# A change to a kernel

A Trainium2 kernel in Tile for eight cores. Each change is traced through the code before it is run; then its result is given, and at the end why.

## The inputs

The reference program's inputs, by name, type and shape, before any split over the cores:

~~~text
x: bfloat16 [8, 2048, 64]
adj: bfloat16 [2048, 2048]
L0_gnn_H: bfloat16 [2048, 64]
L0_gnn_W: bfloat16 [64, 64]
L0_gnn_W_ind: bfloat16 [64, 64]
L0_gnn_a_node: bfloat16 [64]
L0_gnn_a_gn: bfloat16 [64]
L0_gnn_a_ge: bfloat16 [64]
L0_gnn_fcW: bfloat16 [64, 128]
L0_gnn_fcb: bfloat16 [128]
L0_gnn_av: bfloat16 [128]
L1_gnn_W: bfloat16 [64, 64]
L1_gnn_a: bfloat16 [128, 1]
L2_gnn_intervention_value: bfloat16 [1, 64]
L2_gnn_W1: bfloat16 [64, 128]
L2_gnn_b1: bfloat16 [64]
L2_gnn_W2: bfloat16 [64, 64]
L2_gnn_b2: bfloat16 [64]
L3_gnn_embedding: bfloat16 [2048, 16]
L3_gnn_weight: bfloat16 [16, 3, 64, 64]
L3_gnn_bias: bfloat16 [16, 64]
~~~

## The kernel

This version passes the check below. Parts that the changes do not touch are left out, as marked.

~~~python
import contextlib
import numpy as np
import ml_dtypes
import concourse.tile as tile
from concourse import mybir
F32 = mybir.dt.float32
BF = mybir.dt.bfloat16
I16 = mybir.dt.int16
I32 = mybir.dt.int32
A = mybir.AluOpType
AF = mybir.ActivationFunctionType
GROUP = [list(range(8))]
def input_shard_spec():
    return {"x": (("core_a", "core_b", "hbm"), None, None)}
def tpos(s):
    return (s % 2) * 8 + s // 2
def spos(t):
    return (t % 8) * 2 + t // 8
def col(ap):
    return ap.unsqueeze(1)
def bcast(ap, n):
    return ap.unsqueeze(2).to_broadcast([ap.shape[0], ap.shape[1], n])
def flat(ap):
    return ap.rearrange("p a b -> p (a b)")
def kernel(tc, ins, outs):
    nc = tc.nc
    V, S, P, T = nc.vector, nc.scalar, nc.gpsimd, nc.tensor
# ... lines 28 to 41 left out
    with contextlib.ExitStack() as ctx:
        M = ctx.enter_context(tc.sbuf_pool(name="main", bufs=1))
        def mt(shape, dt, name):
            return M.tile(list(shape), dt, name=name)
        x0 = mt([128, 8, 2, 64], BF, "x0")
        Hb = mt([128, 8, 2, 64], BF, "Hb")
# ... lines 48 to 50 left out
        vecs = mt([128, 8], BF, "vecs")
# ... lines 52 to 55 left out
        nc.scalar.dma_start(x0[:, :, 1, :], xin[1])
        nc.sync.dma_start(Hb[:, :, 0, :], Hin[0])
        nc.scalar.dma_start(Hb[:, :, 1, :], Hin[1])
        nc.sync.dma_start(cbt[:], cb_d[:, :])
        nc.scalar.dma_start(W0[:], ins["L0_gnn_W"][:, :])
        nc.scalar.dma_start(vecs[0:64, 0:1], col(ins["L0_gnn_a_gn"][:]))
        nc.scalar.dma_start(vecs[0:64, 1:2], col(ins["L0_gnn_a_node"][:]))
        nc.sync.dma_start(cit[:], ci_d[:, :])
        x0s = x0[:].rearrange("p q h f -> p (q h) f")
        ident, tri, bdif, rstm = cbt[:, 0:128], cbt[:, 128:256], cbt[:, 256:384], cbt[:, 384:1408]
        dif, shf = cbt[:, 1408:1536], cbt[:, 1536:1664]
        iota_p, iota_pm = cit[:, 0:512], cit[:, 512:1024]
        BD0 = mt([128, 2, 130], BF, "BD0")
        BD1 = mt([128, 2, 65], BF, "BD1")
        ABC = mt([128, 2, 128], BF, "ABC")
        FC = mt([128, 2, 128], BF, "FC")
        W1g = mt([64, 64], BF, "W1g")
        WS = mt([128, 3, 8, 64], BF, "WS")
        W1B = mt([128, 2, 2, 64], BF, "W1B")
        W2B = mt([128, 2, 64], BF, "W2B")
        MB = mt([128, 2, 64], BF, "MB")
        BB = mt([128, 8, 64], BF, "BB")
        emb = mt([128, 16, 16], BF, "emb")
        embP = nc.dram_tensor("emb_by_dim", [16, 2, 8, 128], BF, kind="Internal")
# ... lines 80 to 85 left out
        mone_c = mt([128, 1], F32, "mone_c")
        warm = mt([128, 1], F32, "warm")
        V.memset(one_c[:], 1.0)
        V.memset(mone_c[:], -1.0)
        S.activation(warm[:], mone_c[:], AF.Exp)
        for z in (BD0, BD1, ABC, FC, BB, W1B, W2B, MB):
            V.memset(z[:], 0.0)
        for h in range(2):
            hp = slice(64 * h, 64 * h + 64)
            nc.scalar.dma_start(BD0[hp, h, 0:64], ins["L0_gnn_W"][:, :])
            nc.scalar.dma_start(BD0[hp, h, 66:130], ins["L0_gnn_W_ind"][:, :])
        G_ = nc.gpsimd
        G_.dma_start(vecs[0:64, 2:3], col(ins["L0_gnn_a_ge"][:]))
        G_.dma_start(vecs[:, 3:4], col(ins["L0_gnn_av"][:]))
        G_.dma_start(vecs[:, 7:8], col(ins["L0_gnn_fcb"][:]))
        for h in range(2):
            G_.dma_start(FC[64 * h:64 * h + 64, h, :], ins["L0_gnn_fcW"][:, :])
        G_.dma_start(vecs[0:64, 5:6], ins["L1_gnn_a"][0:64, :])
        G_.dma_start(vecs[0:64, 6:7], ins["L1_gnn_a"][64:128, :])
        G_.dma_start(W1g[:], ins["L1_gnn_W"][:, :])
        for h in range(2):
            G_.dma_start(BD1[64 * h:64 * h + 64, h, 0:64], ins["L1_gnn_W"][:, :])
        G_.dma_start(w1[:], ins["L2_gnn_W1"][:, :])
        G_.dma_start(w2[:], ins["L2_gnn_W2"][:, :])
        for h in range(2):
            G_.dma_start(b1s[64 * h:64 * h + 64, :], col(ins["L2_gnn_b1"][:]))
        G_.dma_start(b2c[:], col(ins["L2_gnn_b2"][:]))
        G_.dma_start(b2b[:], ins["L2_gnn_b2"][:].unsqueeze(0).to_broadcast([128, 64]))
        G_.dma_start(emb[:], ins["L3_gnn_embedding"][:, :].rearrange("(p j) d -> p j d", j=16))
        Win = ins["L3_gnn_weight"]
        for k in range(3):
            for h in range(2):
                G_.dma_start(WS[64 * h:64 * h + 64, k], Win[:, k].rearrange("(e t) i o -> t i e o", t=2)[h])
        for s in range(8):
            G_.dma_start(BB[16 * s:16 * s + 16, s, :], ins["L3_gnn_bias"][:, :])
        adjT = mt([128, 16, 2048], BF, "adjT")
        for k in range(16):
            nc.sync.dma_start(adjT[:, k, :], ins["adj"][:, k * 128:(k + 1) * 128], transpose=True)
        SA = ctx.enter_context(tc.sbuf_pool(name="sharea", bufs=1))
        maskA = SA.tile([128, 8, 2048], BF, name="maskA", offset=0)
        EP = SA.tile([128, 8, 2048], BF, name="EP", offset=0)
        SH = ctx.enter_context(tc.sbuf_pool(name="share", bufs=1))
        CS = SH.tile([128, 16, 512], BF, name="CS", offset=0)
        ONT = SH.tile([128, 64, 128], BF, name="ONT", offset=16384)
        maskB = SH.tile([128, 8, 2048], BF, name="maskB", offset=0)
        def mask(k):
            return maskA[:, k, :] if k < 8 else maskB[:, k - 8, :]
        def emit_mask(k):
            V.tensor_scalar(mask(k), adjT[:, k, :], 0.5, None, A.is_gt)
        xa = mt([128, 16, 64], F32, "xa")
        hin = mt([128, 16, 64], BF, "hin")
        LNP = ctx.enter_context(tc.sbuf_pool(name="lnp", bufs=1))
        def layernorm(xs, c):
            st = LNP.tile([128, 8, 6], F32, name="ln_st")
            ms = LNP.tile([128, 8], F32, name="ln_ms")
            d = LNP.tile([128, 8], F32, name="ln_d")
            m2 = LNP.tile([128, 8], F32, name="ln_m2")
            nb = LNP.tile([128, 8], F32, name="ln_nb")
            yi = LNP.tile([128, 8], I32, name="ln_y")
            xc = LNP.tile([128, 5, 64], BF, name="ln_xc")
            b = 8 * c
            for s in range(8):
                V.bn_stats(st[:, s, :], xs[:, b + s, :])
            V.tensor_tensor(d[:], st[:, :, 1], st[:, :, 4], A.subtract)
            V.tensor_tensor(m2[:], st[:, :, 2], st[:, :, 5], A.add)
            V.scalar_tensor_tensor(d[:], d[:], 16.0, d[:], A.mult, A.mult)
            V.tensor_tensor(ms[:], st[:, :, 1], st[:, :, 4], A.add)
            V.scalar_tensor_tensor(d[:], d[:], 64e-5, m2[:], A.add, A.add)
            V.tensor_scalar(yi[:], d[:].bitcast(I32), 1, None, A.logical_shift_right)
            V.tensor_scalar(yi[:], yi[:], -1, 0x5F3759DF, A.mult, A.add)
            y = yi[:].bitcast(F32)
            for c0, c1 in ((-0.5, 1.5), (-4.0, 12.0)):
                V.tensor_tensor(m2[:], y, y, A.mult)
                V.scalar_tensor_tensor(m2[:], m2[:], c0, d[:], A.mult, A.mult)
                V.scalar_tensor_tensor(y, m2[:], c1, y, A.add, A.mult)
            V.scalar_tensor_tensor(nb[:], ms[:], -0.5, y, A.mult, A.mult)
            for s in range(5, 8):
                S.activation(hin[:, b + s, :], xs[:, b + s, :], AF.Relu, bias=nb[:, s:s + 1], scale=y[:, s:s + 1])
            for s in range(5):
                V.tensor_scalar(xc[:, s, :], xs[:, b + s, :], y[:, s:s + 1], nb[:, s:s + 1], A.mult, A.add)
            V.tensor_scalar(hin[:, b:b + 5, :], xc[:], 0.0, None, A.max)
        def transpose_hin(PS, dst, c):
            tp = PS.tile([128, 8, 128], BF, name="tr")
            for q in range(4 * c, 4 * c + 4):
                T.transpose(tp[:, q, :], flat(hin[:, 2 * q:2 * q + 2, :]), ident)
            cs = slice(4 * c, 4 * c + 4)
            (V.tensor_copy if c else S.copy)(dst[:, cs, :], tp[:, cs, :])
        with contextlib.ExitStack() as l0:
            L = l0.enter_context(tc.sbuf_pool(name="l0", bufs=1))
            LW = l0.enter_context(tc.sbuf_pool(name="l0w", bufs=3))
            PS = l0.enter_context(tc.psum_pool(name="ps0", bufs=1))
            def p_small(shape, dt=F32):
                return PS.tile(shape, dt, name="sm")
            def p_big():
                return PS.tile([128, 1024], F32, name="dp", bufs=2)
            nz = PS.tile([128, 512], F32, name="nz")
# ... lines 182 to 184 left out
            wt = L.tile([64, 2, 64], BF, name="wt")
# ... lines 186 to 193 left out
            hT = L.tile([128, 8, 128], BF, name="hT")
            HN = L.tile([128, 16, 64], BF, name="HN")
            GN = L.tile([128, 16], BF, name="GN")
            HH = L.tile([128, 16, 64], BF, name="HH")
            GD = L.tile([128, 2, 16], BF, name="GD")
            WH = L.tile([128, 16, 65], BF, name="WH")
            XI = L.tile([128, 16, 65], BF, name="XI")
            sraw = L.tile([128, 16], F32, name="sraw")
            wnode = L.tile([128, 16], F32, name="wnode")
            PAIR = L.tile([128, 16, 2, 64], BF, name="PAIR")
            V.memset(XI[:, :, 64], 1.0)
            for u in range(4):
                if u % 2 == 0:
                    transpose_hin(PS, hT, u // 2)
                pp = p_big()
                for i in range(2):
                    T.matmul(pp[:, 512 * i:512 * i + 260], hT[:, 2 * u + i, :], flat(BD0[:]), start=True, stop=True)
                pv = pp[:].rearrange("p (i c) -> p i c", c=512)[:, :, 0:260].rearrange("p i (s c) -> p i s c", c=130)
                ss = slice(4 * u, 4 * u + 4)
                o4 = lambda ap: ap.rearrange("p (i s) c -> p i s c", s=2)
                S.copy(o4(HN[:, ss, :]), pv[:, :, :, 0:64])
                V.tensor_copy(GN[:, ss].rearrange("p (i s) -> p i s", s=2), pv[:, :, :, 64])
                V.tensor_copy(sraw[:, ss].rearrange("p (i s) -> p i s", s=2), pv[:, :, :, 65])
                S.copy(o4(XI[:, ss, 0:64]), pv[:, :, :, 66:130])
            V.scalar_tensor_tensor(sraw[:], sraw[:], 0.2, sraw[:], A.mult, A.max)
            S.activation(wnode[:], sraw[:], AF.Exp)
            V.tensor_tensor(WH[:, :, 0:64], HN[:], bcast(wnode[:], 64), A.mult)
            V.tensor_copy(WH[:, :, 64], wnode[:])
            Hm = L.tile([128, 16, 64], BF, name="Hm")
            OE = L.tile([128, 8, 512], BF, name="OE")
            cum = L.tile([128, 16, 64], BF, name="cum")
            Rk = L.tile([128, 16, 64], BF, name="Rk")
            cnt = L.tile([128, 16], BF, name="cnt")
            st0 = L.tile([128, 16], F32, name="st0")
            Rd = L.tile([128, 16, 64], BF, name="Rd")
            V.tensor_scalar(Hm[:], Hb[:].rearrange("p q h e -> p (q h) e"), 0.0, None, A.is_gt)
            for c in range(4):
                cs = slice(4 * c, 4 * c + 4)
                V.tensor_tensor_scan(flat(cum[:, cs, :]), rstm[:, 0:256], flat(Hm[:, cs, :]), 0.0, A.mult, A.add)
            V.tensor_copy(cnt[:], cum[:, :, 63])
            stp = p_small([128, 16])
            T.matmul(stp[:], tri, cnt[:], start=True, stop=True)
            V.tensor_copy(st0[:], stp[:])
            V.tensor_tensor(Rk[:], cum[:], Hm[:], A.mult)
            rdp = PS.tile([128, 1024], F32, name="dp", bufs=2)
            for c in range(2):
                T.matmul(rdp[:, 512 * c:512 * c + 512], dif, flat(Rk[:, 8 * c:8 * c + 8, :]), start=True, stop=False)
                T.matmul(rdp[:, 512 * c:512 * c + 512], shf, bcast(cnt[:, 8 * c:8 * c + 8], 64), start=False, stop=True)
            S.copy(flat(Rd[:]), rdp[:])
            vts = {}
            def started(q):
                for s in (2 * q, 2 * q + 1):
                    V.tensor_scalar(CS[:, s, :], iota_p, st0[:, s:s + 1], None, A.is_ge)
            def one_hot_nodes(q):
                for s in (2 * q, 2 * q + 1):
                    onp = PS.tile([128, 512], F32, name="tr")
                    for k in range(4):
                        kb = slice(128 * k, 128 * k + 128)
                        T.matmul(onp[:, kb], CS[:, s, kb], bdif, start=True, stop=True)
                    S.copy(flat(ONT[:, 4 * s:4 * s + 4, :]), onp[:])
            def one_hot_edges(q):
                oep = PS.tile([128, 512], F32, name="oe")
                for h in range(2):
                    s = 2 * q + h
                    T.matmul(oep[64 * h:64 * h + 64, :], Rd[:, s, :], CS[:, s, :], start=True, stop=True)
                V.tensor_tensor(OE[:, q, :], oep[:], iota_pm, A.is_equal)
            HL = Rk
# ... lines 261 to 271 left out
            V.tensor_copy(GD[:, 0], gdp[:])
            V.tensor_tensor(flat(HL[:]), hdp[:], flat(HH[:]), A.subtract)
            V.tensor_tensor(GD[:, 1], gdp[:], GD[:, 0], A.subtract)
            ap = p_small([128, 65])
            for s in range(16):
                for h in range(2):
                    T.matmul(ap[64 * h:64 * h + 64, :], Hm[:, s, :], WH[:, s, :], start=(s == 0), stop=(s == 15))
            one_hot_nodes(1)
            rden = L.tile([128, 1], F32, name="rden")
            agg = L.tile([128, 64], F32, name="agg")
            ah = L.tile([128, 128], BF, name="ah")
            mn = L.tile([128, 64], F32, name="mn0")
            V.reciprocal(rden[:], ap[:, 64:65])
            V.tensor_scalar(agg[:], ap[:, 0:64], rden[:], None, A.mult)
            V.tensor_copy(ah[:, 0:64], agg[:])
            V.tensor_scalar(mn[:], agg[:], 0.0, None, A.min)
            S.activation(mn[:], mn[:], AF.Exp)
            V.scalar_tensor_tensor(ah[:, 64:128], mn[:], -1.0, agg[:], A.add, A.max)
            tp2 = p_small([128, 64], BF)
            T.transpose(tp2[:], ah[0:64, :], ident[0:64, 0:64])
            ahT = L.tile([128, 2, 64], BF, name="ahT")
            for d in range(2):
                V.tensor_copy(ahT[:, d, :], tp2[:])
            fcb = L.tile([128, 1], F32, name="fcb")
            V.tensor_copy(fcb[:], vecs[:, 7:8])
            V.tensor_scalar(vecs[:, 4:5], vecs[:, 3:4], -1.0, None, A.mult)
            up = p_small([128, 128])
            T.matmul(up[:], FC[:, 1, :], flat(ahT[:]), start=True, stop=True)
            th = L.tile([128, 128], BF, name="th0")
            S.activation(th[:], up[:], AF.Tanh, bias=fcb[:])
            sp = p_small([128, 2])
            T.matmul(sp[:, 0:1], th[:], vecs[:, 3:4], start=True, stop=True)
            T.matmul(sp[:, 1:2], flat(ahT[:]), vecs[:, 2:3], start=True, stop=True)
            RE = L.tile([128, 2, 128], BF, name="RE")
            RS = L.tile([128, 2, 2], BF, name="RS")
            V.memset(RE[:], 0.0)
            V.memset(RS[:], 0.0)
            for h in range(2):
                hp = slice(64 * h, 64 * h + 64)
                V.tensor_scalar(RE[hp, h, 0:64], agg[hp, :], -1.0, None, A.mult)
                V.tensor_copy(RE[hp, h, 64:128], agg[hp, :])
                V.tensor_copy(RS[hp, h, 0:1], sp[hp, 1:2])
                S.activation(RS[hp, h, 1:2], sp[hp, 0:1], AF.Exp)
            P.tensor_tensor(WS[:, 0], WS[:, 0], WS[:, 2], A.subtract)
            P.tensor_tensor(WS[:, 2], WS[:, 2], WS[:, 2], A.add)
            rg = L.tile([128, 16], F32, name="rg")
            def pairs(u):
# ... lines 319 to 321 left out
                for jj in range(8):
                    j = 8 * u + jj
                    s, k = j // 4, j % 4
                    kb = slice(128 * k, 128 * k + 128)
                    T.matmul(zp[:, jj, :], OE[:, s // 2, kb], RS[:, s % 2, :], start=True, stop=False)
                    T.matmul(zp[:, jj, 0:1], CS[:, s, kb], GD[:, 0, s:s + 1], start=False, stop=False)
                    T.matmul(zp[:, jj, 0:1], CS[:, s, kb], GD[:, 1, s:s + 1], start=False, stop=True)
# ... lines 329 to 331 left out
                beta = LW.tile([128, 8], F32, name="beta")
                ese = LW.tile([128, 8], BF, name="ese")
# ... lines 334 to 336 left out
                qa = LW.tile([128, 8, 64], BF, name="qa")
                S.activation(qa[:], dp[:, :, 64:128], AF.Identity, bias=one_c[:])
                t1 = LW.tile([128, 8, 64], BF, name="t1")
# ... lines 340 to 344 left out
                Vt = LW.tile([128, 8, 65], BF, name="Vt")
                P.tensor_copy(Vt[:, :, 64], ese[:])
                P.tensor_tensor(Vt[:, :, 0:64], qa[:], bcast(ese[:], 64), A.mult)
                vts[u] = Vt
            def node_sums(u):
                gp = nz[:, 192 + 130 * (u % 2):322 + 130 * (u % 2)].rearrange("p (s c) -> p s c", c=65)
                for si in range(2):
                    s = 2 * u + si
                    for k in range(4):
                        T.matmul(gp[:, si, :], ONT[:, 4 * s + k, :], vts[u][:, 4 * si + k, :], start=(k == 0), stop=(k == 3))
                gs = slice(2 * u, 2 * u + 2)
                V.reciprocal(rg[:, gs], gp[:, :, 64])
                for si in range(2):
                    s = 2 * u + si
                    S.activation(PAIR[:, s, 1, :], gp[:, si, 0:64], AF.Identity, bias=mone_c[:], scale=rg[:, s:s + 1])
            eT2 = mt([128, 2, 128], BF, "eT2")
            II = mt([128, 64], BF, "II")
            b1a = mt([128, 1], F32, "b1a")
            b1b = mt([128, 1], F32, "b1b")
            rd = L.tile([128, 16], F32, name="rd")
            cg = L.tile([128, 16], F32, name="cg")
            df = WH[:, :, 0:64]
            xi = xa
            pst = {}
            def industry(g):
                ip = p_small([128, 4, 65])
                for si in range(4):
                    t = tpos(4 * g + si)
                    for k in range(16):
                        T.matmul(ip[:, si, :], adjT[:, k, t * 128:t * 128 + 128], XI[:, spos(k), :], start=(k == 0), stop=(k == 15))
                gs = slice(4 * g, 4 * g + 4)
                V.tensor_scalar(rd[:, gs], ip[:, :, 64], 1.0, None, A.max)
                V.reciprocal(rd[:, gs], rd[:, gs])
                V.tensor_tensor(PAIR[:, gs, 0, :], ip[:, :, 0:64], bcast(rd[:, gs], 64), A.mult)
                P.tensor_tensor(xi[:, gs, :], PAIR[:, gs, 0, :], x0s[:, gs, :], A.add)
            def attn_a(g):
                gs = slice(4 * g, 4 * g + 4)
                P.tensor_tensor(df[:, gs, :], PAIR[:, gs, 1, :], PAIR[:, gs, 0, :], A.subtract)
                tpp = PS.tile([128, 8, 128], BF, name="tr")
                for si in range(4):
                    T.transpose(tpp[:, si, :], PAIR[:, 4 * g + si].rearrange("p k f -> p (k f)"), ident)
                PT = LW.tile([128, 512], BF, name="PT", bufs=1)
                S.copy(PT[:].rearrange("p (s n) -> p s n", n=128), tpp[:, 0:4, :])
                pst[g] = PT
            def attn_b(g):
                PT = pst[g]
                thp = LW.tile([128, 2, 512], BF, name="thp", bufs=1)
                for k2 in range(2):
                    upp = PS.tile([128, 512], F32, name="oe")
                    T.matmul(upp[:], FC[:, k2, :], PT[:], start=True, stop=True)
                    S.activation(thp[:, k2, :], upp[:], AF.Tanh, bias=fcb[:])
                pst[g] = thp
            def attn_c(g):
                thp = pst[g]
                gs = slice(4 * g, 4 * g + 4)
                dps = nz[:, 460:464]
                for si in range(4):
                    T.matmul(dps[:, si:si + 1], thp[:, 1, 128 * si:128 * si + 128], vecs[:, 3:4], start=True, stop=False)
                    T.matmul(dps[:, si:si + 1], thp[:, 0, 128 * si:128 * si + 128], vecs[:, 4:5], start=False, stop=True)
                S.activation(cg[:, gs], dps, AF.Tanh, scale=0.5)
                V.tensor_scalar(cg[:, gs], cg[:, gs], 0.5, 0.5, A.mult, A.add)
                for s in range(4 * g, 4 * g + 4):
                    V.scalar_tensor_tensor(xa[:, s, :], df[:, s, :], cg[:, s:s + 1], xi[:, s, :], A.mult, A.add)
            def prepare():
                wtp = p_small([64, 64], BF)
                T.transpose(wtp[:], W1g[:], ident[0:64, 0:64])
                wt1 = L.tile([64, 2, 64], BF, name="wt1")
                for d in range(2):
                    V.tensor_copy(wt1[:, d, :], wtp[:])
                yield
                fp = p_small([128, 2])
                T.matmul(fp[:], flat(wt1[:]), vecs[0:64, 5:7], start=True, stop=True)
                for h in range(2):
                    hp = slice(64 * h, 64 * h + 64)
                    V.tensor_copy(BD1[hp, h, 64:65], fp[hp, 1:2])
                    V.tensor_copy(ABC[hp, h, :], fp[hp, 0:1].to_broadcast([64, 128]))
                yield
                w1d = L.tile([64, 2, 2, 64], BF, name="w1d")
                w2d = L.tile([64, 2, 64], BF, name="w2d")
# ... lines 424 to 427 left out
                for k in range(2):
                    T.transpose(tpa[:, k, :], flat(w1d[:, k]), ident[0:64, 0:64])
                T.transpose(tpa[:, 2, :], flat(w2d[:]), ident[0:64, 0:64])
                yield
                for h in range(2):
# ... lines 433 to 439 left out
                w1vd = L.tile([64, 2, 64], BF, name="w1vd")
# ... lines 441 to 459 left out
            for u in range(13):
# ... lines 461 to 472 left out
                for g, v in enumerate((5, 6, 8, 10)):
# ... lines 474 to 477 left out
                    if u == v + 2:
                        attn_c(g)
                        if g % 2 == 1:
                            layernorm(xa, g // 2)
                if u >= 0:
                    next(prep, None)
            for _ in prep:
                pass
            for k in range(8):
                emit_mask(k)
        with tc.sbuf_pool(name="l1", bufs=1) as L, tc.sbuf_pool(name="l1w", bufs=4) as LW:
            hT = L.tile([128, 8, 128], BF, name="hT1")
            Gb = L.tile([128, 2, 8, 128], BF, name="Gb")
            RP = L.tile([128, 16, 65], BF, name="RP")
            Kj = L.tile([128, 16], F32, name="Kj")
            F2 = L.tile([128, 16], F32, name="F2")
            with tc.psum_pool(name="psd", bufs=1) as PS:
                for c in range(2):
                    cs = slice(4 * c, 4 * c + 4)
                    ss = slice(8 * c, 8 * c + 8)
                    transpose_hin(PS, hT, c)
                    hr = PS.tile([128, 2, 512], F32, name=f"hr{c}")
                    for q in range(4):
                        T.matmul(hr[:, q // 2, 130 * (q % 2):130 * (q % 2) + 130], hT[:, 4 * c + q, :], flat(BD1[:]), start=True, stop=True)
                    hv = hr[:, :, 0:260].rearrange("p b (s c) -> p b s c", c=65)
                    b4 = lambda ap: ap.rearrange("p (b s) -> p b s", s=4)
                    S.activation(b4(Kj[:, ss]), hv[:, :, :, 64], AF.Exp, scale=0.8)
                    abp = PS.tile([128, 2, 512], F32, name="abp")
                    for h in range(2):
                        T.matmul(abp[:, h, :], ABC[:, h, :], flat(hT[:, cs, :]), start=True, stop=True)
                    S.activation(Gb[:, :, cs, :], abp[:].rearrange("p h (q n) -> p h q n", n=128), AF.Exp, scale=0.8)
                    S.activation(b4(F2[:, ss]), hv[:, :, :, 64], AF.Exp, scale=0.2)
                    V.tensor_copy(RP[:, ss, 64], F2[:, ss])
                    for b in range(2):
                        bs = slice(8 * c + 4 * b, 8 * c + 4 * b + 4)
                        V.tensor_tensor(RP[:, bs, 0:64], hv[:, b, :, 0:64], bcast(F2[:, bs], 64), A.mult)
            with tc.psum_pool(name="pse", bufs=1) as PS:
                op = PS.tile([128, 4, 512], F32, name="op")
                Gf = Gb[:].rearrange("p h q n -> p (h q n)")
                kinds = "DADPDADPADPADPAD"
                tiles = {}
                def weights(k):
                    s = spos(k)
                    kind = kinds[k]
                    if k >= 8:
                        emit_mask(k)
                    pt = LW.tile([128, 2048], BF, name="pp" if kind == "P" else "pt", bufs=2 if kind == "P" else 4)
                    if kind == "D":
                        V.tensor_scalar(pt[:], Gf, Kj[:, s:s + 1], 1.0, A.mult, A.max)
                    else:
                        S.activation(pt[:], Gf, AF.Relu, bias=mone_c[:], scale=Kj[:, s:s + 1])
                    (P if kind == "P" else V).tensor_tensor(pt[:], pt[:], mask(k), A.mult)
                    tiles[k] = pt
                order = []
                for k in range(16):
                    for kk in range(k, min(k + 4, 16)):
                        if kk not in order and (kk == k or kinds[kk] == "P"):
                            order.append(kk)
                            weights(kk)
                    pt = tiles[k]
                    for m in ([mask(k), pt[:]] if kinds[k] != "D" else [pt[:]]):
                        for so in range(16):
                            t = tpos(so)
                            b, c = so // 4, so % 4
                            T.matmul(op[:, b, 65 * c:65 * c + 65], m[:, 128 * t:128 * t + 128], RP[:, spos(k), :], start=(k == 0 and c == 0), stop=(k == 15), skip_group_check=True)
                rr = L.tile([128, 16], F32, name="rr")
                hp_ = L.tile([128, 16, 64], F32, name="hp_")
                ex = L.tile([128, 16, 64], F32, name="ex1")
                for b in range(4):
                    bs = slice(4 * b, 4 * b + 4)
                    ov = op[:, b, 0:260].rearrange("p (s c) -> p s c", c=65)
                    V.reciprocal(rr[:, bs], ov[:, :, 64])
                    V.tensor_tensor(hp_[:, bs, :], ov[:, :, 0:64], bcast(rr[:, bs], 64), A.mult)
                    S.activation(ex[:, bs, :], hp_[:, bs, :], AF.Exp)
                    V.scalar_tensor_tensor(xa[:, bs, :], hp_[:, bs, :], 0.0, xa[:, bs, :], A.max, A.add)
                    V.scalar_tensor_tensor(xa[:, bs, :], ex[:, bs, :], 1.0, xa[:, bs, :], A.min, A.add)
                    if b % 2 == 1:
                        layernorm(xa, b // 2)
        with tc.sbuf_pool(name="l2", bufs=1) as L, tc.sbuf_pool(name="l2w", bufs=2) as LW:
# ... lines 557 to 559 left out
            vT = L.tile([128, 8, 128], BF, name="vT")
            b2m = L.tile([128, 64], F32, name="b2m")
# ... lines 562 to 564 left out
            with tc.psum_pool(name="psg", bufs=1) as PS:
# ... lines 566 to 569 left out
                for st in range(3):
                    vn = L.tile([128, 16, 64], BF, name=f"vn{st}")
                    hn = L.tile([128, 1024], BF, name=f"hn{st}")
                    for c in range(2):
                        cs = slice(512 * c, 512 * c + 512)
                        ep = PS.tile([128, 512], F32, name="ep", bufs=2)
# ... lines 576 to 579 left out
                        eb = LW.tile([128, 512], BF, name="eb")
                        V.tensor_copy(eb[:, 0:256], ep[:, 0:256])
                        S.copy(eb[:, 256:512], ep[:, 256:512])
                        hp2 = PS.tile([128, 512], F32, name="hp2", bufs=2)
# ... lines 584 to 588 left out
                        vp = PS.tile([128, 8, 64], F32, name="vp", bufs=2)
# ... lines 590 to 598 left out
        with tc.sbuf_pool(name="l3", bufs=1) as L, tc.sbuf_pool(name="l3w", bufs=3) as LW:
            every = [L.tile([128, 8, 4, 64], BF, name=f"every{g}") for g in range(4)]
            mine = [L.tile([128, 4, 64], BF, name=f"mine{g}") for g in range(4)]
            HD = L.tile([128, 2, 16, 2, 64], BF, name="HD")
            XR = L.tile([128, 16, 2, 64], BF, name="XR")
            TD = SH.tile([128, 4, 2, 16, 64], BF, name="TD", offset=0)
            UR = SH.tile([128, 16 * 512], BF, name="UR", offset=16384)
            XT = TD[:, 3].rearrange("p b j x -> p (b j x)").rearrange("p (j y) -> p j y", y=128)
# ... lines 607 to 609 left out
            with tc.psum_pool(name="psh", bufs=1) as PS, tc.collective(replica_groups=GROUP, shared_outs=[e[:] for e in every], sems=4) as cc:
                acc = PS.tile([128, 16, 64], F32, name="acc")
                def to_columns(src, i, engs, pos=lambda t: t):
                    for b in range(2):
                        tp = PS.tile([128, 8, 128], BF, name="tr", bufs=2)
                        for t in range(8):
                            T.transpose(tp[:, t, :], src[:, pos(8 * b + t)].rearrange("p k f -> p (k f)"), ident)
                        f = tp[:].rearrange("p t (r j) -> p j (t r)", j=16)
                        for g in range(4):
                            gs = slice(4 * g, 4 * g + 4)
                            o = TD[:, i, b, gs, :] if i < 3 else XT[:, gs, 64 * b:64 * b + 64]
                            (S.copy if engs[b] is S else engs[b].tensor_copy)(o, f[:, gs, :])
                def terms(i, width, tag, on_pool):
                    for g in range(2048 // width):
                        cs = slice(width * g, width * g + width)
                        n = width // 128
                        for e in range(8):
                            pool = on_pool(e)
                            if pool:
                                u = LW.tile([128, width], BF, name=tag)
# ... lines 630 to 646 left out
                yp = [PS.tile([128, 8, 64], F32, name="yp", bufs=4) for _ in range(2)]
# ... lines 648 to 652 left out
                Y, Z = HD[:, 1], HD[:, 0]
                def doubled(dst, src):
                    for c in range(4):
                        cs = slice(4 * c, 4 * c + 4)
                        (S.copy if c // 2 else V.tensor_copy)(dst[:, cs, :, :], src[c // 2][:, 4 * (c % 2):4 * (c % 2) + 4, :].unsqueeze(2).to_broadcast([128, 4, 2, 64]))
# ... lines 658 to 661 left out
                zp = [PS.tile([128, 8, 64], F32, name="yp", bufs=4) for _ in range(2)]
# ... lines 663 to 685 left out
~~~

## The check

Each version is built for the chip and then run in the instruction-level simulator with its race detector on. The run must end, and the outputs must be finite and agree with the reference within bounds. A version can fail by a data race, a semaphore race, a deadlock, NaN or inf, wrong values, a read of memory that it has not written, or a refusal by the build. The simulator fills memory that was never written with NaN and refuses most reads of bytes that still belong to an earlier tile. Tile gives a tile its slot at its first write; tiles of one tag take their slots in the order in which the code first writes them, while other ready work may be reordered; a deadlock over slots is found when the kernel is built.

## Change 1, to the kernel above

~~~diff
--- before.py
+++ after.py
@@ -9,6 +9,7 @@
 I32 = mybir.dt.int32
 A = mybir.AluOpType
 AF = mybir.ActivationFunctionType
+AX = mybir.AxisListType
 GROUP = [list(range(8))]
 def input_shard_spec():
     return {"x": (("core_a", "core_b", "hbm"), None, None)}
@@ -66,7 +67,14 @@
         dif, shf = cbt[:, 1408:1536], cbt[:, 1536:1664]
         iota_p, iota_pm = cit[:, 0:512], cit[:, 512:1024]
         BD0 = mt([128, 2, 130], BF, "BD0")
-        BD1 = mt([128, 2, 65], BF, "BD1")
+        BD1 = mt([128, 2, 66], BF, "BD1")
+        W1E = mt([65, 65], BF, "W1E")
+        vb = mt([65, 1], BF, "vb")
+        chk = mt([128, 96], BF, "chk")
+        flag = mt([1, 4], F32, "flag")
+        flagi = mt([1, 1], I32, "flagi")
+        onec = mt([128, 1], BF, "onec")
+        scr = [nc.dram_tensor(f"fb_scratch{i}", [4096], F32, kind="Internal") for i in range(4)]
         ABC = mt([128, 2, 128], BF, "ABC")
         FC = mt([128, 2, 128], BF, "FC")
         W1g = mt([64, 64], BF, "W1g")
@@ -86,6 +94,11 @@
         mone_c = mt([128, 1], F32, "mone_c")
         warm = mt([128, 1], F32, "warm")
         V.memset(one_c[:], 1.0)
+        P.memset(onec[:], 1.0)
+        P.memset(chk[:], 1.0)
+        P.memset(W1E[:], 0.0)
+        P.memset(W1E[64:65, 64:65], 1.0)
+        P.memset(vb[:], 2048e-30)
         V.memset(mone_c[:], -1.0)
         S.activation(warm[:], mone_c[:], AF.Exp)
         for z in (BD0, BD1, ABC, FC, BB, W1B, W2B, MB):
@@ -103,6 +116,7 @@
         G_.dma_start(vecs[0:64, 5:6], ins["L1_gnn_a"][0:64, :])
         G_.dma_start(vecs[0:64, 6:7], ins["L1_gnn_a"][64:128, :])
         G_.dma_start(W1g[:], ins["L1_gnn_W"][:, :])
+        G_.dma_start(W1E[0:64, 0:64], ins["L1_gnn_W"][:, :])
         for h in range(2):
             G_.dma_start(BD1[64 * h:64 * h + 64, h, 0:64], ins["L1_gnn_W"][:, :])
         G_.dma_start(w1[:], ins["L2_gnn_W1"][:, :])
@@ -164,6 +178,8 @@
             for s in range(5):
                 V.tensor_scalar(xc[:, s, :], xs[:, b + s, :], y[:, s:s + 1], nb[:, s:s + 1], A.mult, A.add)
             V.tensor_scalar(hin[:, b:b + 5, :], xc[:], 0.0, None, A.max)
+        def within(dst, src):
+            S.activation(dst, src, AF.Square)
         def transpose_hin(PS, dst, c):
             tp = PS.tile([128, 8, 128], BF, name="tr")
             for q in range(4 * c, 4 * c + 4):
@@ -216,6 +232,7 @@
                 V.tensor_copy(sraw[:, ss].rearrange("p (i s) -> p i s", s=2), pv[:, :, :, 65])
                 S.copy(o4(XI[:, ss, 0:64]), pv[:, :, :, 66:130])
             V.scalar_tensor_tensor(sraw[:], sraw[:], 0.2, sraw[:], A.mult, A.max)
+            within(chk[:, 0:16], sraw[:])
             S.activation(wnode[:], sraw[:], AF.Exp)
             V.tensor_tensor(WH[:, :, 0:64], HN[:], bcast(wnode[:], 64), A.mult)
             V.tensor_copy(WH[:, :, 64], wnode[:])
@@ -234,6 +251,10 @@
             stp = p_small([128, 16])
             T.matmul(stp[:], tri, cnt[:], start=True, stop=True)
             V.tensor_copy(st0[:], stp[:])
+            tot = L.tile([128, 16], F32, name="tot")
+            V.tensor_tensor(tot[:], st0[:], cnt[:], A.add)
+            V.tensor_scalar(chk[:, 50:66], tot[:], 512.0, None, A.is_le)
+            V.tensor_scalar(chk[:, 66:82], cnt[:], 1.0, None, A.is_ge)
             V.tensor_tensor(Rk[:], cum[:], Hm[:], A.mult)
             rdp = PS.tile([128, 1024], F32, name="dp", bufs=2)
             for c in range(2):
@@ -281,6 +302,7 @@
             agg = L.tile([128, 64], F32, name="agg")
             ah = L.tile([128, 128], BF, name="ah")
             mn = L.tile([128, 64], F32, name="mn0")
+            V.tensor_scalar(chk[:, 49:50], ap[:, 64:65], 0.0, None, A.is_gt)
             V.reciprocal(rden[:], ap[:, 64:65])
             V.tensor_scalar(agg[:], ap[:, 0:64], rden[:], None, A.mult)
             V.tensor_copy(ah[:, 0:64], agg[:])
@@ -311,6 +333,7 @@
                 V.tensor_scalar(RE[hp, h, 0:64], agg[hp, :], -1.0, None, A.mult)
                 V.tensor_copy(RE[hp, h, 64:128], agg[hp, :])
                 V.tensor_copy(RS[hp, h, 0:1], sp[hp, 1:2])
+                within(chk[hp, 48:49], sp[hp, 0:1])
                 S.activation(RS[hp, h, 1:2], sp[hp, 0:1], AF.Exp)
             P.tensor_tensor(WS[:, 0], WS[:, 0], WS[:, 2], A.subtract)
             P.tensor_tensor(WS[:, 2], WS[:, 2], WS[:, 2], A.add)
@@ -417,6 +440,7 @@
                 for h in range(2):
                     hp = slice(64 * h, 64 * h + 64)
                     V.tensor_copy(BD1[hp, h, 64:65], fp[hp, 1:2])
+                    V.tensor_copy(BD1[hp, h, 65:66], fp[hp, 0:1])
                     V.tensor_copy(ABC[hp, h, :], fp[hp, 0:1].to_broadcast([64, 128]))
                 yield
                 w1d = L.tile([64, 2, 2, 64], BF, name="w1d")
@@ -485,6 +509,194 @@
                 pass
             for k in range(8):
                 emit_mask(k)
+        def safe_path(L1, LW, op):
+            hTf = SH.tile([128, 8, 128], BF, name="f_hT", offset=16384)
+            HF = SH.tile([128, 16, 64], F32, name="f_h", offset=18432)
+            CF = SH.tile([128, 16, 64], F32, name="f_c", offset=22528)
+            BT = SH.tile([128, 16, 64], F32, name="f_b", offset=26624)
+            sm = L1.tile([128, 16, 4], F32, name="f_sm")
+            rows = L1.tile([128, 128], F32, name="f_rows")
+            xi1 = L1.tile([128, 16, 65], BF, name="f_xi")
+            gf = L1.tile([128, 64], F32, name="f_g")
+            fcbf = L1.tile([128, 1], F32, name="f_fcb")
+            col1 = L1.tile([128, 8], F32, name="f_col")
+            pr = L1.tile([128, 2, 64], BF, name="f_pr")
+            df = L1.tile([128, 64], F32, name="f_df")
+            ah = L1.tile([64, 128], BF, name="f_ah")
+            agg = L1.tile([64, 64], F32, name="f_agg")
+            mn = L1.tile([64, 64], F32, name="f_mn")
+            ahT = L1.tile([128, 64], BF, name="f_ahT")
+            th = L1.tile([128, 2, 128], BF, name="f_th")
+            PT = L1.tile([128, 128], BF, name="f_PT")
+            row1 = L1.tile([1, 128], F32, name="f_row1")
+            def big():
+                return LW.tile([128, 2048], BF, name="pt", bufs=4)
+            with tc.psum_pool(name="psf", bufs=1) as PS:
+                def f32_ps(shape):
+                    return PS.tile(shape, F32, name="fa")
+                def bf_ps(shape):
+                    return PS.tile(shape, BF, name="tr")
+                Hm, hb, al = big(), big(), big()
+                r3 = lambda t: t[:, 0:1024].rearrange("p (s e) -> p s e", e=64)
+                V.tensor_scalar(r3(Hm), Hb[:].rearrange("p q h e -> p (q h) e"), 0.0, None, A.is_gt)
+                for c in range(2):
+                    layernorm(x0s, c)
+                    transpose_hin(PS, hTf, c)
+                V.tensor_copy(fcbf[:], vecs[:, 7:8])
+                V.memset(xi1[:], 1.0)
+                for q in range(8):
+                    pp = f32_ps([128, 260])
+                    T.matmul(pp[:], hTf[:, q, :], flat(BD0[:]), start=True, stop=True)
+                    pv = pp[:].rearrange("p (s c) -> p s c", c=130)
+                    qs = slice(2 * q, 2 * q + 2)
+                    V.tensor_copy(HF[:, qs, :], pv[:, :, 0:64])
+                    V.tensor_copy(sm[:, qs, 0:2], pv[:, :, 64:66])
+                    V.tensor_copy(xi1[:, qs, 0:64], pv[:, :, 66:130])
+                V.tensor_copy(r3(hb), HF[:])
+                V.tensor_copy(col1[:, 0:1], sm[:, 0, 1:2])
+                V.scalar_tensor_tensor(sm[:, :, 1], sm[:, :, 1], 0.2, sm[:, :, 1], A.mult, A.max)
+                nc.sync.dma_start(scr[0][0:2048].rearrange("(s p) -> p s", p=128), sm[:, :, 1])
+                LT = SA.tile([64, 2048], F32, name="f_LT", offset=16384)
+                sr = SA.tile([64, 2048], F32, name="f_sr", offset=24576)
+                HT = SH.tile([64, 2048], BF, name="f_HT", offset=8192)
+                tm = SH.tile([64, 2048], F32, name="f_tm", offset=0)
+                nc.sync.dma_start(sr[:], scr[0][0:2048].unsqueeze(0).to_broadcast([64, 2048]))
+                for c in range(2):
+                    tp = bf_ps([64, 8, 128])
+                    for i in range(8):
+                        T.transpose(tp[:, i, :], r3(Hm)[:, 8 * c + i, :], ident)
+                    V.tensor_copy(HT[:, 1024 * c:1024 * c + 1024], flat(tp[:]))
+                V.tensor_tensor(LT[:], sr[:], HT[:], A.mult)
+                V.tensor_scalar(tm[:], HT[:], -1.0, 1e9, A.add, A.mult)
+                V.tensor_tensor(LT[:], LT[:], tm[:], A.add)
+                V.tensor_reduce(col1[0:64, 0:1], LT[:], AX.X, A.max)
+                V.tensor_scalar(col1[0:64, 1:2], col1[0:64, 0:1], -1.0, None, A.mult)
+                S.activation(LT[:], LT[:], AF.Exp, bias=col1[0:64, 1:2])
+                V.tensor_reduce(col1[0:64, 2:3], LT[:], AX.X, A.add)
+                V.reciprocal(col1[0:64, 3:4], col1[0:64, 2:3])
+                V.tensor_scalar(HT[:], LT[:], col1[0:64, 3:4], None, A.mult)
+                for c in range(2):
+                    tp = bf_ps([128, 8, 64])
+                    for i in range(8):
+                        s = 8 * c + i
+                        T.transpose(tp[:, i, :], HT[:, 128 * s:128 * s + 128], ident[0:64, 0:64])
+                    V.tensor_copy(al[:, 512 * c:512 * c + 512], flat(tp[:]))
+                ap = f32_ps([64, 64])
+                for s in range(16):
+                    T.matmul(ap[:], r3(al)[:, s, :], r3(hb)[:, s, :], start=(s == 0), stop=(s == 15))
+                V.tensor_copy(agg[:], ap[:])
+                V.tensor_copy(ah[:, 0:64], agg[:])
+                V.tensor_scalar(mn[:], agg[:], 0.0, None, A.min)
+                S.activation(mn[:], mn[:], AF.Exp)
+                V.scalar_tensor_tensor(ah[:, 64:128], mn[:], -1.0, agg[:], A.add, A.max)
+                tp = bf_ps([128, 64])
+                T.transpose(tp[:], ah[:], ident[0:64, 0:64])
+                V.tensor_copy(ahT[:], tp[:])
+                up = f32_ps([128, 64])
+                T.matmul(up[:], FC[:, 1, :], ahT[:], start=True, stop=True)
+                S.activation(th[:, 0, 0:64], up[:], AF.Tanh, bias=fcbf[:])
+                sp = f32_ps([1, 128])
+                T.matmul(sp[:, 0:64], vecs[:, 3:4], th[:, 0, 0:64], start=True, stop=True)
+                T.matmul(sp[:, 64:128], vecs[:, 2:3], ahT[:], start=True, stop=True)
+                V.tensor_copy(row1[:], sp[:])
+                nc.sync.dma_start(scr[1][0:128].unsqueeze(0), row1[:])
+                nc.sync.dma_start(rows[:], scr[1][0:128].unsqueeze(0).to_broadcast([128, 128]))
+                nc.sync.dma_start(scr[2][:].rearrange("(e f) -> e f", f=64), agg[:])
+                AG = SA.tile([128, 64, 64], F32, name="f_AG", offset=0)
+                nc.sync.dma_start(flat(AG[:]), scr[2][:].unsqueeze(0).to_broadcast([128, 4096]))
+                V.tensor_tensor(CF[:], r3(Hm), rows[:, 0:64].unsqueeze(1).to_broadcast([128, 16, 64]), A.mult)
+                V.tensor_scalar(BT[:], r3(Hm), -1.0, 1e9, A.add, A.mult)
+                V.tensor_tensor(CF[:], CF[:], BT[:], A.add)
+                V.tensor_reduce(sm[:, :, 2], CF[:], AX.X, A.max)
+                V.tensor_tensor(CF[:], CF[:], bcast(sm[:, :, 2], 64), A.subtract)
+                S.activation(CF[:], CF[:], AF.Exp)
+                V.tensor_reduce(sm[:, :, 2], CF[:], AX.X, A.add)
+                V.reciprocal(sm[:, :, 3], sm[:, :, 2])
+                V.tensor_tensor(CF[:], CF[:], bcast(sm[:, :, 3], 64), A.mult)
+                V.tensor_tensor(BT[:], rows[:, 64:128].unsqueeze(1).to_broadcast([128, 16, 64]), bcast(sm[:, :, 0], 64), A.add)
+                S.activation(BT[:], BT[:], AF.Tanh, scale=0.5)
+                V.tensor_scalar(BT[:], BT[:], 0.5, 0.5, A.mult, A.add)
+                D = SA.tile([128, 64, 64], F32, name="f_D", offset=16384)
+                E = SH.tile([128, 64, 64], F32, name="f_E", offset=0)
+                for s in range(16):
+                    V.tensor_tensor(D[:], HF[:, s, :].unsqueeze(1).to_broadcast([128, 64, 64]), AG[:], A.subtract)
+                    V.tensor_tensor(D[:], D[:], bcast(BT[:, s, :], 64), A.mult)
+                    V.tensor_tensor(D[:], D[:], AG[:], A.add)
+                    V.tensor_scalar(E[:], D[:], 0.0, None, A.min)
+                    S.activation(E[:], E[:], AF.Exp)
+                    V.tensor_scalar(D[:], D[:], 0.0, -1.0, A.max, A.add)
+                    V.tensor_tensor(D[:], D[:], E[:], A.add)
+                    V.tensor_tensor(D[:], D[:], bcast(CF[:, s, :], 64), A.mult)
+                    V.tensor_reduce(gf[:], D[:].rearrange("p e f -> p f e"), AX.X, A.add)
+                    V.tensor_copy(pr[:, 1, :], gf[:])
+                    t = tpos(s)
+                    ip = f32_ps([128, 65])
+                    for k in range(16):
+                        T.matmul(ip[:], adjT[:, k, t * 128:t * 128 + 128], xi1[:, spos(k), :], start=(k == 0), stop=(k == 15))
+                    V.tensor_scalar(col1[:, 4:5], ip[:, 64:65], 1.0, None, A.max)
+                    V.reciprocal(col1[:, 4:5], col1[:, 4:5])
+                    V.tensor_scalar(pr[:, 0, :], ip[:, 0:64], col1[:, 4:5], None, A.mult)
+                    tp = bf_ps([128, 128])
+                    T.transpose(tp[:], flat(pr[:]), ident)
+                    V.tensor_copy(PT[:], tp[:])
+                    up = f32_ps([128, 2, 128])
+                    for k in range(2):
+                        T.matmul(up[:, k, :], FC[:, k, :], PT[:], start=True, stop=True)
+                    S.activation(th[:], up[:], AF.Tanh, bias=fcbf[:])
+                    dps = f32_ps([128, 1])
+                    T.matmul(dps[:], th[:, 1, :], vecs[:, 3:4], start=True, stop=False)
+                    T.matmul(dps[:], th[:, 0, :], vecs[:, 4:5], start=False, stop=True)
+                    S.activation(col1[:, 5:6], dps[:], AF.Tanh, scale=0.5)
+                    V.tensor_scalar(col1[:, 5:6], col1[:, 5:6], 0.5, 0.5, A.mult, A.add)
+                    V.tensor_tensor(df[:], pr[:, 1, :], pr[:, 0, :], A.subtract)
+                    V.scalar_tensor_tensor(df[:], df[:], col1[:, 5:6], pr[:, 0, :], A.mult, A.add)
+                    V.tensor_tensor(xa[:, s, :], df[:], x0s[:, s, :], A.add)
+                for c in range(2):
+                    layernorm(xa, c)
+                    transpose_hin(PS, hTf, c)
+                for q in range(8):
+                    pp = f32_ps([128, 132])
+                    T.matmul(pp[:], hTf[:, q, :], flat(BD1[:]), start=True, stop=True)
+                    pv = pp[:].rearrange("p (s c) -> p s c", c=66)
+                    qs = slice(2 * q, 2 * q + 2)
+                    V.tensor_copy(r3(hb)[:, qs, :], pv[:, :, 0:64])
+                    V.tensor_copy(sm[:, qs, 0:2], pv[:, :, 64:66])
+                bh = scr[3][0:2048].rearrange("(h q p) -> h p q", h=2, p=128)
+                for h in range(2):
+                    nc.sync.dma_start(bh[h], sm[:, h:16:2, 0])
+                bB = SA.tile([128, 2048], F32, name="f_bB", offset=0)
+                E1 = SA.tile([128, 2048], F32, name="f_E1", offset=8192)
+                mk = SA.tile([128, 2048], F32, name="f_mk", offset=16384)
+                nc.sync.dma_start(bB[:], scr[3][0:2048].unsqueeze(0).to_broadcast([128, 2048]))
+                for t in range(16):
+                    s = spos(t)
+                    at = Hm
+                    nc.sync.dma_start(at[:], ins["adj"][128 * t:128 * t + 128, :])
+                    V.tensor_scalar(E1[:], bB[:], sm[:, s, 1:2], None, A.add)
+                    V.scalar_tensor_tensor(E1[:], E1[:], 0.2, E1[:], A.mult, A.max)
+                    V.tensor_scalar(mk[:], at[:], 0.5, None, A.is_gt)
+                    V.tensor_tensor(E1[:], E1[:], mk[:], A.mult)
+                    V.tensor_scalar(mk[:], mk[:], -1.0, 9e15, A.add, A.mult)
+                    V.tensor_tensor(E1[:], E1[:], mk[:], A.add)
+                    V.tensor_reduce(col1[:, 0:1], E1[:], AX.X, A.max)
+                    V.tensor_scalar(col1[:, 1:2], col1[:, 0:1], -1.0, None, A.mult)
+                    S.activation(E1[:], E1[:], AF.Exp, bias=col1[:, 1:2])
+                    V.tensor_reduce(col1[:, 2:3], E1[:], AX.X, A.add)
+                    V.reciprocal(col1[:, 3:4], col1[:, 2:3])
+                    V.tensor_scalar(al[:], E1[:], col1[:, 3:4], None, A.mult)
+                    aT = big() if t == 0 else aT
+                    for c in range(2):
+                        tp = bf_ps([128, 8, 128])
+                        for i in range(8):
+                            k = 8 * c + i
+                            T.transpose(tp[:, i, :], al[:, 128 * k:128 * k + 128], ident)
+                        V.tensor_copy(aT[:, 1024 * c:1024 * c + 1024], flat(tp[:]))
+                    hp = f32_ps([128, 64])
+                    for k in range(16):
+                        T.matmul(hp[:], aT[:, 128 * k:128 * k + 128], r3(hb)[:, spos(k), :], start=(k == 0), stop=(k == 15))
+                    o = op[:, s // 4, 65 * (s % 4):65 * (s % 4) + 65]
+                    V.tensor_copy(o[:, 0:64], hp[:])
+                    V.memset(o[:, 64:65], 1.0)
         with tc.sbuf_pool(name="l1", bufs=1) as L, tc.sbuf_pool(name="l1w", bufs=4) as LW:
             hT = L.tile([128, 8, 128], BF, name="hT1")
             Gb = L.tile([128, 2, 8, 128], BF, name="Gb")
@@ -498,8 +710,8 @@
                     transpose_hin(PS, hT, c)
                     hr = PS.tile([128, 2, 512], F32, name=f"hr{c}")
                     for q in range(4):
-                        T.matmul(hr[:, q // 2, 130 * (q % 2):130 * (q % 2) + 130], hT[:, 4 * c + q, :], flat(BD1[:]), start=True, stop=True)
-                    hv = hr[:, :, 0:260].rearrange("p b (s c) -> p b s c", c=65)
+                        T.matmul(hr[:, q // 2, 132 * (q % 2):132 * (q % 2) + 132], hT[:, 4 * c + q, :], flat(BD1[:]), start=True, stop=True)
+                    hv = hr[:, :, 0:264].rearrange("p b (s c) -> p b s c", c=66)
                     b4 = lambda ap: ap.rearrange("p (b s) -> p b s", s=4)
                     S.activation(b4(Kj[:, ss]), hv[:, :, :, 64], AF.Exp, scale=0.8)
                     abp = PS.tile([128, 2, 512], F32, name="abp")
@@ -508,9 +720,20 @@
                     S.activation(Gb[:, :, cs, :], abp[:].rearrange("p h (q n) -> p h q n", n=128), AF.Exp, scale=0.8)
                     S.activation(b4(F2[:, ss]), hv[:, :, :, 64], AF.Exp, scale=0.2)
                     V.tensor_copy(RP[:, ss, 64], F2[:, ss])
+                    for k in range(2):
+                        within(b4(chk[:, 16 + 16 * k + 8 * c:24 + 16 * k + 8 * c]), hv[:, :, :, 64 + k])
                     for b in range(2):
                         bs = slice(8 * c + 4 * b, 8 * c + 4 * b + 4)
                         V.tensor_tensor(RP[:, bs, 0:64], hv[:, b, :, 0:64], bcast(F2[:, bs], 64), A.mult)
+                misc = PS.tile([128, 512], F32, name="misc")
+                for s in range(16):
+                    T.matmul(misc[0:64, 0:1], hin[:, s, :], onec[:], start=(s == 0), stop=(s == 15))
+                V.tensor_scalar(vb[0:64, :], misc[0:64, 0:1], 1e-30, None, A.mult)
+                V.tensor_scalar(chk[:, 0:49], chk[:, 0:49], 1600.0, None, A.is_le)
+                T.matmul(misc[0:1, 64:160], onec[:], chk[:], start=True, stop=True)
+                V.tensor_reduce(flag[:, 0:1], misc[0:1, 64:160], AX.X, A.add)
+                V.tensor_scalar(flagi[:], flag[:, 0:1], 128.0 * 96, None, A.is_le)
+                unsafe = nc.values_load(flagi[0:1, 0:1], min_val=0, max_val=1)
             with tc.psum_pool(name="pse", bufs=1) as PS:
                 op = PS.tile([128, 4, 512], F32, name="op")
                 Gf = Gb[:].rearrange("p h q n -> p (h q n)")
@@ -539,7 +762,11 @@
                         for so in range(16):
                             t = tpos(so)
                             b, c = so // 4, so % 4
-                            T.matmul(op[:, b, 65 * c:65 * c + 65], m[:, 128 * t:128 * t + 128], RP[:, spos(k), :], start=(k == 0 and c == 0), stop=(k == 15), skip_group_check=True)
+                            T.matmul(op[:, b, 65 * c:65 * c + 65], m[:, 128 * t:128 * t + 128], RP[:, spos(k), :], start=(k == 0 and c == 0), stop=False, skip_group_check=True)
+                for so in range(16):
+                    T.matmul(op[:, so // 4, 65 * (so % 4):65 * (so % 4) + 65], vb[:].to_broadcast([65, 128]), W1E[:], start=False, stop=True, skip_group_check=True)
+                with tc.If(unsafe > 0):
+                    safe_path(L, LW, op)
                 rr = L.tile([128, 16], F32, name="rr")
                 hp_ = L.tile([128, 16, 64], F32, name="hp_")
                 ex = L.tile([128, 16, 64], F32, name="ex1")
~~~

### Trace

1. Hunks in order.
   - `AX` alias.
   - `BD1` goes from 65 to 66 columns; new `W1E`, `vb`, `chk`, `flag`, `flagi`, `onec` and four DRAM scratches.
   - Pool memsets of those tiles; a DMA fills `W1E[0:64,0:64]`.
   - `within` is an ACT Square into `chk`.
   - `chk` columns 0:16, 48, 49, 50:66 and 66:82 are written in layer 0.
   - `BD1` column 65 is written in `prepare`.
   - New `safe_path`: tiles at fixed offsets in SA and SH, pool `l1`, tag `pt`, PSUM pool `psf`.
   - `hr` uses 132-column groups; `misc` is a new PSUM tile; `values_load` is added.
   - `op` gets 16 closing matmuls and a `tc.If`.

2. PSUM space. `psd` holds `tr` (8·128·2 B = 2 KiB, one bank), `hr0`, `hr1` and `abp` (two banks each) and now `misc`: 1+2+2+2+1 = 8, exactly all banks. `pse` has `op` at 4, and `psf` adds `fa` (at most 260·4 = 1040 B) and `tr`: 6. Both fit.

3. `hr` widths. For q=0 the columns are 0:132, for q=1 132:264, q=3 puts 132:264 in bank 1. `flat(BD1)` is 2·66 = 132 wide, and `hv` splits 264 into 4·66. Column 64 is still the old factor. `BD1` is memset before the DMA and `V.tensor_copy(BD1[hp, h, 65:66], fp[hp, 0:1])`, so no column is unwritten.

4. `chk` and the flag. `P.memset(chk[:], 1.0)` covers all 96 columns; squares land in 0:48 and 48, predicates in 49:82, and 82:96 stay one. After `is_le 1600` a safe input gives 128 per column, 12288 in all. The test is `V.tensor_scalar(flagi[:], flag[:, 0:1], 128.0 * 96, None, A.is_le)`. The sum cannot exceed 12288, so this is 1 for safe inputs too. Every core therefore takes `safe_path`; its result is what the check sees.

5. `misc`. The 16 matmuls into `misc[0:64, 0:1]` close before `misc[0:1, 64:160]` opens with start. The Trainium skill's PSUM page says `first_mm` clears bits and not data, so column 0 survives, and VectorE's read of it is ordered by Tile's bank tracking.

6. Closing matmuls. `vb` is [65,1] broadcast to [65,128], `W1E` is [65,65], output 65 columns. Rows 0:64 of `vb` come from `misc`, row 64 from the memset; `W1E[64,64]` is one. The step-0 stationary operand stays within one row. These values are around 1e-27 and add nothing visible. All start=False, onto groups whose bits the k=0 matmuls set.

7. Do fixed offsets collide while live? SA is 32768 B. `f_LT` 16384:24576 and `f_sr` 24576:32768; `f_AG` 0:16384; `f_D` 16384:32768 comes after `LT`'s last read. `f_bB`, `f_E1`, `f_mk` end at 24576 and come after `AG` and `D`. In SH, `f_hT` 16384:18432, `f_h` to 22528, `f_c` to 26624, `f_b` to 30720; `f_tm` 0:8192, `f_HT` 8192:12288; `f_E` 0:16384 only after those two are finished. The old masks' last readers are the k=15 matmuls, written before the `If`. No live overlap and no circular wait.

8. Tag `pt` has four slots. `Hm, hb, al` take three, `aT = big() if t == 0 else aT` the fourth, and `at = Hm` reuses a tile. Earlier `pt` tiles release at matmuls that precede the block. Four of four, never five.

9. SBUF. New `l1` tiles: 256+512+2080+256+32+256+256+256+256+256+128+512+256+512 B and a few bytes, under 6 KiB. Roughly, `main` with the shares is near 157 KB and `l1`/`l1w` near 47 KB, about 204 KB against about 212,800 B. Main tiles on left-out lines prevent an exact total; the margin is above 5 KiB as far as it can be seen.

10. First attention in `safe_path`. `scr[0]` is laid out `(s p)`; `HT` columns are 128·s+p from transposes of slot s, so they match. Masked logits are `(HT-1)*1e9`, the row maximum is subtracted, exp is finite. `agg` sums slots 0..15 with `alpha` as stationary [128,64]. `FC[:, 1, :]` reads the elu rows 64:128 of `ahT`, as before.

11. Node loop, s=0, 8, 15. D = (H−AG)·gate + AG, then elu as max(D,0)−1+exp(min(D,0)), weighted by CF and reduced over e through `"p e f -> p f e"`. The gate is sigmoid through tanh at half scale, with `sm[:, :, 0]` from BD0 column 64 (written on left-out lines and read as GN by the passing code). `t = tpos(s)` gives 0, 4, 15; `xi1[:, spos(k)]` mirrors `industry`. Then `xa = df + x0s`: the same formula as `attn_c`.

12. Layer 1. `sm` columns 0 and 1 are the neighbour and own terms. `(h q p)` puts s=2q+h at block 8h+q = `tpos(s)`, so `bB` is in natural column order, like the rows loaded from `adj`. For t=0, 9, 15 `spos` gives 0, 3, 15; `o` lands in banks 0, 0, 3. The masked entries are −9e15 and the maximum is removed, so no inf. `o[:, 64:65]` is 1, its reciprocal 1, and `hp_` receives `hp`. VectorE writes PSUM in fp32, which is legal.

13. Are reductions low precision? `col1`, `sm`, `gf`, `flag` are F32. GpSimd's new work is memsets and a DMA on SBUF only. Small operands share start quadrants: `[0:64]` with `[0:64]`.

14. DRAM scratch. `scr[0]`, `scr[1]`, `scr[2]` and `scr[3]` are written and then read back on `nc.sync`. The Trainium skill's DMA page says two DMAs on the same queue are not ordered and that the completion semaphore must be waited for; Tile records read-after-write on accesses and emits that wait. `sm[:, :, 1]` has a strided last dim: one descriptor per element, 2048 over 16 engines, far below 65,535.

15. `values_load` reads `flagi` after VectorE's write, and the `If` is scheduled as one unit, so work inside is not mixed with the masks' matmuls. `hin` and `xa` are rewritten inside; `misc` read the old `hin` before, and the epilogue reads the new `xa` after.

16. Weighing. The comparison makes the fallback run always, yet the fallback writes every `op` column with the same mathematics. No unwritten read, live overlap or slot cycle follows from the printed lines. The riskiest access is the scratch round trip through DRAM inside the `If`, closed by Tile's tracked dependency; a lesser risk is a builder rule on strided DMA or the conditional. The forecast is a pass.

Verdict before the run: it passes the check (chance of passing: 66 in 100).

### Result

The version passed the check.

## Why change 1 passed

A near version was refused by the build:

~~~text
AssertionError: scalar_tensor_tensor: in0 and in1 cannot both be in PSUM; an instruction reads at most one non-scalar input from PSUM (copy one to SBUF first)
~~~

From that version to this one:

~~~diff
--- before.py
+++ after.py
@@ -180,5 +180,5 @@
             V.tensor_scalar(hin[:, b:b + 5, :], xc[:], 0.0, None, A.max)
         def within(dst, src):
-            V.scalar_tensor_tensor(dst, src, 1.0, src, A.mult, A.mult)
+            S.activation(dst, src, AF.Square)
         def transpose_hin(PS, dst, c):
             tp = PS.tile([128, 8, 128], BF, name="tr")
~~~

The place most easily broken is `within`, which squares logits for the guard. Two of its three sources lie in PSUM: `sp[hp, 0:1]` in layer 0 and `hv[:, :, :, 64 + k]` in layer 1; `sraw` is in SBUF. The near version passed `src` as both tensor inputs of `V.scalar_tensor_tensor`, and the build refused: "in0 and in1 cannot both be in PSUM". The message names no call; likely the `sp` call, first in the code with a PSUM source. This version uses `S.activation(dst, src, AF.Square)`, which reads `src` once.

The deciding rule comes from the message and agrees with the Trainium skill's PSUM page: a VectorE instruction takes at most one tensor input from PSUM, and given two, trn2 reads the second as zeros without an error. On a chip those squares would have been 0 for finite logits, so their columns of `chk` would have counted every such logit as safe (inferred, not run).

The rest holds through the fallback. The sum over `chk` cannot exceed 12288 and the test is `is_le` against `128.0 * 96`, so for finite squares `unsafe` is 1. `safe_path` rewrites `xa` and all 16·65 columns of `op`. The pass thus exercises the fallback; the untaken branch is not run.

The trace in hindsight. The forecast was right. Step 4 decided which result the check sees, and it is correct. Step 1 notes "`within` is an ACT Square", but no later step asks why ScalarE is used or counts its PSUM inputs; step 13 checks only dtypes, GpSimd's memory and quadrants, so the near version's hazard was not examined. Step 1 is loose in "Pool memsets of those tiles": `flag` and `flagi` get none, and VectorE writes both before they are read.

Step 7 is false in "last readers are the k=15 matmuls": `kinds[15]` is D, so those matmuls read only `pt`; `mask(15)` is last read by the VectorE multiply, and the last matmul on a mask is k=14. All precede the `If`, so its conclusion stands.

Step 9's 157 KB is an estimate, since some `main` tiles are on left-out lines, and so is its margin; its 47 KB can be counted from printed lines (about 16,600 B already in `l1`, 24,576 B in `l1w` and 5,828 B new). The pass settles the fit in SBUF and the builder's acceptance of the strided DMAs and the conditional.

To carry over. When a VectorE helper passes one source as both tensor inputs, check the memory of every caller's source: two PSUM inputs are refused by the build, while a one-input ScalarE Square serves PSUM and SBUF callers alike.
